# A change to a kernel

A Trainium2 kernel in raw Bass. Each change is traced through the code before it is run; then its result is given, and at the end why.

## The inputs

From the reference program:

~~~python
kernel_name = 'mk_conv_preact_d1_conv_nchw256_r2_ec796a'
_drawn_inputs = setup_inputs
def setup_inputs(seed: int=0):
    np.random.seed(seed)
    _w = jnp.asarray
    def _rec_inputs():
        import jax
        import jax.numpy as jnp
        _gk = jax.random.key(seed)
        x = -0.0002928 + 1 * jax.random.normal(jax.random.fold_in(_gk, 1), (4, 128, 32, 32), jnp.float32)
        return x
    x = _rec_inputs()
    def _L0_conv_setup():
        import jax, jax.numpy as jnp
        import numpy as np
        THRESHOLD = 10.0
        K = 24
        EPS = 1e-09
        BN_EPS = 1e-05
        key = jax.random.key(seed)
        k0, k1, k2, k3 = jax.random.split(key, 4)
        B, C, H, W = (4, 128, 32, 32)
        x = jax.random.normal(k0, (B, C, H, W), jnp.float32)
        fc_w = jax.random.normal(k1, (C, C), jnp.float32) * (1.0 / np.sqrt(C))
        fc_b = jax.random.normal(k2, (C,), jnp.float32) * 0.01
        dist_w = jax.random.normal(k3, (32, C), jnp.float32) * (1.0 / np.sqrt(C))
        bn_gamma = jnp.ones((C,), jnp.float32)
        bn_beta = jnp.zeros((C,), jnp.float32)
        return {'x': x, 'fc_w': fc_w, 'fc_b': fc_b, 'dist_w': dist_w, 'bn_gamma': bn_gamma, 'bn_beta': bn_beta}
    _L0_conv_all = _L0_conv_setup()
    _L0_conv_in = {k: v for k, v in _L0_conv_all.items() if k in ('fc_w', 'fc_b', 'dist_w', 'bn_gamma', 'bn_beta')}
    del _L0_conv_all
    return {'x': x, 'L0_conv_fc_w': _L0_conv_in['fc_w'], 'L0_conv_fc_b': _L0_conv_in['fc_b'], 'L0_conv_dist_w': _L0_conv_in['dist_w'], 'L0_conv_bn_gamma': _L0_conv_in['bn_gamma'], 'L0_conv_bn_beta': _L0_conv_in['bn_beta']}
def setup_inputs(seed=0):
    import zlib
    import numpy as np
    out = dict(_drawn_inputs(seed))
    spreads = {'L0_conv_bn_gamma': (1.0, 0.2), 'L0_conv_bn_beta': (0.0, 0.1)}
    factors = {}
    for name, (base, spread) in spreads.items():
        noise = np.random.default_rng([zlib.crc32(name.encode()), seed]).standard_normal(out[name].shape)
        drawn = base * np.exp(spread * noise) if base else spread * noise
        out[name] = jnp.asarray(drawn.astype(out[name].dtype))
    for name, factor in factors.items():
        out[name] = (out[name] * factor).astype(out[name].dtype)
    return out
~~~

## The kernel

This version passes the check below. Parts that the changes do not touch are left out, as marked.

~~~python
from contextlib import ExitStack
import concourse.bass as bass
from concourse import mybir
from concourse.alu_op_type import AluOpType as ALU
import numpy as np
ACT = mybir.ActivationFunctionType
AX = mybir.AxisListType
F32 = mybir.dt.float32
BF16 = mybir.dt.bfloat16
I32 = mybir.dt.int32
P = 128
B, C, N, E = 4, 128, 1024, 32
TILES = N // P
ALL = B * TILES
HALF = N // 2
TH = TILES // 2
PIECES = 3
NEAREST = 24
CHUNK = 64
CHUNKS = N // CHUNK
GROUP = 4
GN_EPS, BN_EPS, DEG_EPS = 1e-5, 1e-5, 1e-9
assert GN_EPS == BN_EPS
KEYS = 8
HS = TILES
SIGNS = 3
THRS = 4
LAG = 2
AHEAD = 5
X_STEP, EMB_STEP, EMB_FIRST = 3, 6, 1
T_BLOCKS = HALF // (C + 1)
T_BANKS = -(-TILES // T_BLOCKS)
ROWS = E + 2
SECOND = P // 2
LAST_IN = -float(np.nextafter(np.float32(100), np.float32(200))) / 2
FIRST_OUT = -float(np.nextafter(np.float32(-2 * LAST_IN), np.float32(200))) / 2
FULL = N - 2 * NEAREST
UNDER = P * FULL - 0.5
UNDER_BITS = int(np.float32(UNDER).view(np.int32))
KEY_SCALE = float(np.nextafter(np.float32(1), np.float32(0)))
SELF_NOISE = 2.0 ** -11
SELF_MOST = 49.0
LOWEST = -3.0e38
HIGHEST = -1.0e-20
C_GROUP, C_IDENT, C_SQ, C_LR = 0, P, 2 * P, 3 * P
C_ONE = C_LR + 4
C_END = C_ONE + 1
# ... lines 48 to 52 left out
    for row in (0, SECOND):
# ... lines 54 to 59 left out
def halves():
    return [(h, slice(h * HALF, (h + 1) * HALF)) for h in range(2)]
def build(nc, x, fc_wT, fc_b, dist_wide, gamma, beta, const, norm_rows, inv_rows, out):
    ctx = ExitStack()
    with ctx:
        def sb(name, shape, dt=F32):
            return ctx.enter_context(nc.sbuf_tensor(name, shape, dt))
        def ps(name, shape, dt=F32):
            return ctx.enter_context(nc.psum_tensor(name, shape, dt))
        def sem(name):
            return ctx.enter_context(nc.semaphore(name))
# ... lines 71 to 73 left out
        cst = sb("cst", [P, C_END])
# ... lines 75 to 91 left out
        right = sb("right", [P, 2, N])
        nsq = sb("nsq", [P, B, TILES])
        vast = sb("vast", [P, TILES])
        noise = sb("noise", [P, B, TILES])
        x32 = sb("x32", [P, N])
        xr32 = sb("xr32", [P, N])
        xp = sb("xp", [P, 2, TILES, PIECES * C + 1], BF16)
        key = sb("key", [P, KEYS, N])
        cand = sb("cand", [P, 2, CHUNKS, 8])
        cwork = sb("cwork", [P, 2, CHUNKS * 8])
        top = sb("top", [P, 3, 8])
        thr = sb("thr", [P, THRS])
        low = sb("low", [P, THRS])
        least = sb("least", [P, THRS])
        work = sb("work", [P, N])
        sign = sb("sign", [P, SIGNS, N], BF16)
        H = sb("H", [P, HS, N], BF16)
        HT = sb("HT", [P, 2, TILES, N], BF16)
        cs = sb("cs", [P, B, TILES])
        picked = sb("picked", [P, 1])
        rdv = sb("rdv", [P, B, TILES])
# ... lines 113 to 116 left out
        dvb = sb("dvb", [P, 2, N])
# ... lines 118 to 122 left out
        pg = ps("pg", [P, 2, HALF])
        pt = ps("pt", [P, T_BANKS, HALF])
        po = ps("po", [P, 2, HALF])
        misc = ps("misc", [P, HALF])
        names = ("const_in d_in w_in x_in0 x_in1 x_in23 out_done setup ones_cols gstat gmean gdm gvar gsd gscale "
                 "xn0_ready xn_ready filled drained e_sq n_filled l_made r_made norm_out norm_in x_hi x_res x_mid "
                 "x_lo limited signed lowered flagged flag_read clipped key_used h_ready h_used t_scaled t_hi t_res "
                 "t_mid t_lo rdv_ready rdv_out dvb_in spread dvb_made o_ready o_used y_ready step slow_step stats_done bn_sd "
                 "bn_affine silu_done summed filler_set").split()
        s = {n: sem("s_" + n) for n in names}
        ht_in = [sem(f"s_ht_in{t}") for t in range(TILES)]
        def x_cols(b, t, q, wide=C):
            at = q * C + (q > 0)
            return xp[:, b % 2, t, at:at + wide]
        T_GROUPS = [[(0, 3), (3, 1)], [(4, 2), (6, 2)]]
        g_sums = [misc, misc, po[:, 0, :]]
        block = ctx.enter_context(nc.Block())
        first_pairs = [("emb", 0, 0), ("key", 0, 0), ("key", 0, 1), ("x", 0, 0), ("key", 0, 2), ("key", 0, 3),
                       ("key", 0, 4)]
        def pairs_of_step(b, t):
            got = []
            k = b * TILES + t + AHEAD
            if k < ALL:
                got.append(("key", k // TILES, k % TILES))
            if t == X_STEP and b + 1 < B:
                got.append(("x", b + 1, 0))
            if b == 0 and t == EMB_FIRST:
                got.append(("emb", 1, 0))
            if t == EMB_STEP and b + 2 < B:
                got.append(("emb", b + 2, 0))
            return got
        pair = {f: p for p, f in enumerate(first_pairs + [f for b in range(B) for t in range(TILES)
                                                           for f in pairs_of_step(b, t)])}
        GATHER = {}
        for b in range(1, B):
            for t in range(3, TILES):
                GATHER[b, t] = (b - 1, 10 if b == B - 1 and t > 3 else 8)
            if b + 1 < B:
                GATHER[b + 1, 0] = (b - 1, 8)
        def parts(b):
            return [(0, HALF), (HALF, 3 * HALF // 2), (3 * HALF // 2, N)] if b == B - 1 else [(0, HALF), (HALF, N)]
        def out_bank(b, i):
            a, z = parts(b)[i]
            return ([pg[:, 0, :], pg[:, 1, :], misc] if b == B - 1 else [po[:, 0, :], po[:, 1, :]])[i][:, 0:z - a]
        SILUS = [(b, a, z) for b in range(B) for a, z in ([(0, HALF), (HALF, N)] if b == 0 else
                                                          parts(b) if b == B - 1 else [(0, N)])]
        SUMS = [(b, a, z) for b in range(B) for a, z in parts(b)]
        def silus_before(b, z):
            return 1 + [sb == b and sa < z <= sz for sb, sa, sz in SILUS].index(True)
        @block.sync
        def _(sp):
            sp.dma_start(x_sb[:, 0, 0:HALF], x[0, :, 0:HALF]).then_inc(s["x_in0"], 16)
            sp.dma_start(cst[:, :], const).then_inc(s["const_in"], 16)
            sp.wait_ge(s["x_in0"], 32)
            sp.dma_start(x_sb[:, 1, :], x[1]).then_inc(s["x_in1"], 16)
            sp.dma_start(x_sb[:, 2:B, :], x[2:B].rearrange("b c n -> c b n")).then_inc(s["x_in23"], 16)
            def norms_out(b):
                sp.wait_ge(s["r_made"], 2 * (b + 1))
                sp.dma_start(norm_rows[b:b + 1, :], right[E:E + 1, b % 2, :]).then_inc(s["norm_out"], 16)
            def norms_in(b):
                sp.wait_ge(s["norm_out"], 16 * (b + 1))
                sp.dma_start(nsq[:, b, :], norm_rows[b, :].rearrange("(t p) -> p t", p=P),
                             allow_slow_non_contiguous=True).then_inc(s["norm_in"], 16)
            def inverse_out(b):
                sp.wait_ge(s["rdv_ready"], b + 1)
                sp.dma_start(inv_rows[b, :].rearrange("(t p) -> p t", p=P), rdv[:, b, :],
                             allow_slow_non_contiguous=True).then_inc(s["rdv_out"], 16)
            def inverse_in(b):
                if b > 1:
                    sp.wait_ge(s["o_used"], 2 * (b - 1))
                sp.wait_ge(s["rdv_out"], 16 * (b + 1))
                sp.dma_start(dvb[:, b % 2, :], inv_rows[b:b + 1, :].to_broadcast([P, N])).then_inc(s["dvb_in"], 16)
            def transpose(b, t):
                k = b * TILES + t
                if t == 0 and b > 1:
                    sp.wait_ge(s["o_ready"], 2 * (b - 1))
                sp.wait_ge(s["h_ready"], k + 1)
                sp.dma_start_transpose(HT[:, b % 2, :, t * P:(t + 1) * P], H[:, k % HS, :])\
                    .then_inc(ht_in[t], 16)
# ... lines 202 to 204 left out
            norms_in(1)
            for b in range(B):
                for t in range(TILES):
                    transpose(b, t)
                    if b > 0 and t == 0:
                        inverse_in(b - 1)
                    if t == EMB_STEP - 1 and b + 2 < B:
                        norms_out(b + 2)
                    if t == EMB_STEP and b + 2 < B:
                        norms_in(b + 2)
                    if t == TILES - 1 and b < B - 1:
                        inverse_out(b)
            for i, (b, a, z) in enumerate(SUMS):
                sp.wait_ge(s["summed"], i + 1)
                sp.dma_start(out[b, :, a:z], y[:, b, a:z]).then_inc(s["out_done"], 16)
            sp.wait_ge(s["out_done"], 16 * len(SUMS))
        @block.tensor
        def _(pe):
# ... lines 223 to 225 left out
            def group_means(k, a, z):
                pe.wait_ge(s["gstat"], k + 1)
                pe.matmul(g_sums[k][:, 0:z - a], group, gn_mv[:, a:z, 0], start=True, stop=True).then_inc(s["gmean"], 1)
            def group_variances(k, a, z):
                pe.wait_ge(s["gdm"], k + 1)
                pe.matmul(g_sums[k][:, B:B + z - a], group, gn_q[:, a:z], start=True, stop=True).then_inc(s["gvar"], 1)
            def bank_free(p, h):
                if p > 0:
                    pe.wait_ge(s["drained"], 2 * (p - 1) + h + 1)
            def embed(b):
                p = pair["emb", b, 0]
                if b == 0:
                    pe.wait_ge(s["d_in"], 16)
                else:
                    pe.wait_ge(s["xn_ready"], b)
                for h, cols in halves():
                    if b == 0:
                        pe.wait_ge(s["xn0_ready"], h + 1)
                    bank_free(p, h)
                    pe.matmul(pg[:, h, :], dW[:, :], xn[:, b, cols], start=True, stop=False,
                              skip_group_check=True).then_inc(s["filled"], 1)
            def norms(b):
                for h, cols in halves():
                    rows = slice(h * SECOND, h * SECOND + E)
                    pe.wait_ge(s["e_sq"], 2 * b + h + 1)
                    pe.matmul(pg[:, h, :], sqsum[rows, :], esq[rows, cols], start=False, stop=True,
                              skip_group_check=True).then_inc(s["n_filled"], 1)
            def fill_x(b):
                p = pair["x", b, 0]
                if b == 0:
                    pe.wait_ge(s["w_in"], 16 * 4)
                for h, _ in halves():
                    bank_free(p, h)
                    for i in range(TH):
                        n = h * HALF + i * P
                        mm = pe.matmul(pg[:, h, i * C:(i + 1) * C], xn[:, b, n:n + P], wT[:, :], start=True, stop=True,
                                       skip_group_check=True)
                    mm.then_inc(s["filled"], 1)
            def fill_key(b, t):
                p = pair["key", b, t]
                for h, cols in halves():
                    if t == 0:
                        pe.wait_ge(s["r_made"], 2 * b + h + 1)
                        pe.wait_ge(s["l_made"], 2 * b + 1)
                    if t == TH and h == 0:
                        pe.wait_ge(s["l_made"], 2 * b + 2)
                    bank_free(p, h)
                    rows = slice(h * SECOND, h * SECOND + ROWS)
                    pe.matmul(pg[:, h, :], left[rows, b % 2, t * P:(t + 1) * P], right[rows, b % 2, cols],
                              start=True, stop=True).then_inc(s["filled"], 1)
            def flag(k):
                pe.wait_ge(s["lowered"], k + 1)
                if k > 0:
                    pe.wait_ge(s["flag_read"], k)
                pe.matmul(misc[0:1, 0:1], low[:, k % THRS:k % THRS + 1], cst[:, C_ONE:C_ONE + 1], start=True,
                          stop=True).then_inc(s["flagged"], 1)
            def scatter(k):
                b, t = divmod(k, TILES)
                if t == 0:
                    pe.wait_ge(s["x_lo"], 2 * (b + 1))
                    if b == 0:
                        pe.wait_ge(s["ones_cols"], 1)
                    if b > 0:
                        pe.wait_ge(s["t_scaled"], 2 * b)
                pe.wait_ge(s["h_ready"], k + 1)
                for j in range(TILES):
                    lhs = H[:, k % HS, j * P:(j + 1) * P]
                    at = j % T_BLOCKS * (C + 1)
                    for q in range(PIECES):
                        wide = C + 1 if q == 0 else C
                        mm = pe.matmul(pt[:, j // T_BLOCKS, at:at + wide], lhs, x_cols(b, t, q, wide),
                                       start=(t == 0 and j % T_BLOCKS == 0 and q == 0),
                                       stop=(t == TILES - 1 and q == PIECES - 1), skip_group_check=True)
                mm.then_inc(s["h_used"], 1)
            gathered = [0] * B
            def gather(b, n):
                for i in range(gathered[b], gathered[b] + n):
                    part, q, j = i // (PIECES * TILES), i // TILES % PIECES, i % TILES
                    a, z = parts(b)[part]
                    if i == 0:
                        for t in range(TILES):
                            pe.wait_ge(ht_in[t], 16 * (b + 1))
                        if b == B - 1:
                            pe.wait_ge(s["drained"], 2 * len(pair))
                            pe.wait_ge(s["flag_read"], ALL)
                    if q == 0 and j == 0 and 0 < b < B - 1:
                        pe.wait_ge(s["o_used"], 2 * (b - 1) + part + 1)
                    if part == 0 and j % TH == 0:
                        pe.wait_ge(s[("t_hi", "t_mid", "t_lo")[q]], 2 * b + j // TH + 1)
                    mm = pe.matmul(out_bank(b, part), tp[:, b % 2, q, j * C:(j + 1) * C],
                                   HT[:, b % 2, j, a:z], start=(j == 0 and q == 0),
                                   stop=(j == TILES - 1 and q == PIECES - 1), skip_group_check=True)
                    if q == PIECES - 1 and j == TILES - 1:
                        mm.then_inc(s["o_ready"], 1)
                gathered[b] += n
            def spread_inverse(b):
                pe.wait_ge(s["rdv_ready"], b + 1)
                for h in range(2):
                    pe.wait_ge(s["o_used"], 2 * (b - 1) + h + 1)
                    for i in range(TH):
                        t = h * TH + i
                        mm = pe.matmul(po[:, h, i * P:(i + 1) * P], rdv[:, b, t:t + 1].to_broadcast([P, P]), ident,
                                       start=True, stop=True, skip_group_check=True)
                    mm.then_inc(s["spread"], 1)
            def keep_busy(n):
                for i in range(n):
                    pe.matmul(po[:, i % 2, :], filler[:, 0:P], filler[:, :], start=True, stop=True,
                              skip_group_check=True)
            pe.wait_ge(s["filler_set"], 1)
            keep_busy(12)
# ... lines 336 to 346 left out
            fill_key(0, 1)
            keep_busy(2)
            fill_x(0)
            fill_key(0, 2)
            keep_busy(3)
            fill_key(0, 3)
            keep_busy(3)
            fill_key(0, 4)
            keep_busy(3)
            for b in range(B):
                for t in range(TILES):
                    k = b * TILES + t
                    for kind, bb, tt in pairs_of_step(b, t):
                        if kind == "key":
                            fill_key(bb, tt)
                        if kind == "x":
                            fill_x(bb)
                        if kind == "emb":
                            embed(bb)
                    if k == EMB_FIRST:
                        norms(1)
                    if k <= LAG:
                        keep_busy(3)
                    if k > LAG:
                        scatter(k - LAG - 1)
                    if (b, t) in GATHER:
                        gather(*GATHER[b, t])
                    if t == EMB_STEP and b + 2 < B:
                        norms(b + 2)
                    if k > 0:
                        flag(k - 1)
                    if k == 2:
                        group_means(2, 2, B)
                    if k == 3:
                        group_variances(2, 2, B)
            scatter(ALL - 3)
            flag(ALL - 1)
            scatter(ALL - 2)
            scatter(ALL - 1)
            spread_inverse(B - 1)
            gather(B - 1, len(parts(B - 1)) * PIECES * TILES)
        @block.scalar
        def _(act):
# ... lines 390 to 397 left out
            def group_sd(k, a, z):
                act.wait_ge(s["gvar"], k + 1)
                act.activation(gn_sd[:, a:z], g_sums[k][:, B:B + z - a], ACT.Sqrt, bias=eps_col[:, :]).then_inc(s["gsd"], 1)
            def squares(b):
                p = pair["emb", b, 0]
                for h, cols in halves():
                    act.wait_ge(s["filled"], 2 * p + h + 1)
                    act.activation(esq[:, cols], pg[:, h, :], ACT.Square).then_inc(s["e_sq"], 1)
            def operands(b):
                for h, cols in halves():
                    act.wait_ge(s["n_filled"], 2 * b + h + 1)
                    if b > 1:
                        act.wait_ge(s["norm_out"], 16 * (b - 1))
                    act.activation(left[:, b % 2, cols], pg[:, h, :], ACT.Identity, scale=cst[:, C_LR:C_LR + 1],
                                   bias=cst[:, C_LR + 1:C_LR + 2]).then_inc(s["l_made"], 1)
                    if b > 0:
                        act.activation(right[:, b % 2, cols], pg[:, h, :], ACT.Identity, scale=cst[:, C_LR + 2:C_LR + 3],
                                       bias=cst[:, C_LR + 3:C_LR + 4]).then_inc(s["r_made"], 1)
                for h in range(2):
                    act.wait_ge(s["l_made"], 2 * b + h + 1)
                    act.wait_ge(s["r_made"], 2 * b + h + 1)
                    act.sem_inc(s["drained"], 1)
            def drain_x(b):
                p = pair["x", b, 0]
                for h, cols in halves():
                    act.wait_ge(s["filled"], 2 * p + h + 1)
                    if b > 0:
                        act.wait_ge(s["x_lo"], 2 * (b - 1) + h + 1)
                    if b > 1:
                        act.wait_ge(s["h_used"], TILES * (b - 1))
                    act.activation(x32[:, cols], pg[:, h, :], ACT.Copy).then_inc(s["x_hi"], 1)
                    act.wait_ge(s["x_hi"], 4 * b + 2 * h + 1)
                    act.sem_inc(s["drained"], 1)
                    act.activation(x_cols(b, slice(h * TH, (h + 1) * TH), 0),
                                   x32[:, cols].rearrange("p (t c) -> p t c", c=C), ACT.Copy).then_inc(s["x_hi"], 1)
            def x_middle(b):
                for h in range(2):
                    act.wait_ge(s["x_res"], 2 * b + h + 1)
                    act.activation(x_cols(b, slice(h * TH, (h + 1) * TH), 1),
                                   xr32[:, h * HALF:(h + 1) * HALF].rearrange("p (t c) -> p t c", c=C),
                                   ACT.Copy).then_inc(s["x_mid"], 1)
            def drain_key(b, t):
                p = pair["key", b, t]
                k = b * TILES + t
                for h, cols in halves():
                    act.wait_ge(s["filled"], 2 * p + h + 1)
                    if h == 0 and k >= KEYS:
                        act.wait_ge(s["key_used"], k - KEYS + 1)
                    act.activation(key[:, k % KEYS, cols], pg[:, h, :], ACT.Copy).then_inc(s["drained"], 1)
            def mark(k):
                b, t = divmod(k, TILES)
                act.wait_ge(s["limited"], k + 1)
                if k >= SIGNS:
                    act.wait_ge(s["clipped"], k - SIGNS + 1)
                act.activation(sign[:, k % SIGNS, :], key[:, k % KEYS, :], ACT.Sign, scale=-KEY_SCALE,
                               bias=thr[:, k % THRS:k % THRS + 1], accum_out=cs[:, b, t:t + 1]).then_inc(s["signed"], 1)
            def t_high(b):
                for h, cols in halves():
                    act.wait_ge(s["t_scaled"], 2 * b + h + 1)
                    if h == 0 and b > 1:
                        act.wait_ge(s["o_ready"], 2 * (b - 1))
                    act.activation(tp[:, b % 2, 0, cols], t32[:, cols], ACT.Copy).then_inc(s["t_hi"], 1)
            def t_middle(b):
                for h, cols in halves():
                    act.wait_ge(s["t_res"], 2 * b + h + 1)
                    act.activation(tp[:, b % 2, 1, cols], tr32[:, cols], ACT.Copy).then_inc(s["t_mid"], 1)
            def spread_copy(b):
                for h, cols in halves():
                    act.wait_ge(s["spread"], h + 1)
                    act.activation(dvb[:, b % 2, cols], po[:, h, :], ACT.Copy).then_inc(s["dvb_made"], 1)
            group_sd(0, 0, 1)
            squares(0)
            operands(0)
            drain_key(0, 0)
            group_sd(1, 1, 2)
            drain_key(0, 1)
            drain_x(0)
            drain_key(0, 2)
            x_middle(0)
            drain_key(0, 3)
            drain_key(0, 4)
            for b in range(B):
                for t in range(TILES):
                    k = b * TILES + t
                    if k == 4:
                        group_sd(2, 2, B)
                    if k > 0:
                        mark(k - 1)
                    for kind, bb, tt in pairs_of_step(b, t):
                        if kind == "key":
                            drain_key(bb, tt)
                        if kind == "x":
                            drain_x(bb)
                        if kind == "emb":
                            squares(bb)
                            operands(bb)
                    if t == X_STEP + 1 and b + 1 < B:
                        x_middle(b + 1)
                    if b > 0 and t == 2:
                        t_high(b - 1)
                    if b > 0 and t == 3:
                        t_middle(b - 1)
            mark(ALL - 1)
            t_high(B - 1)
            t_middle(B - 1)
            spread_copy(B - 1)
            act.wait_ge(s["stats_done"], 1)
            act.activation(bn_s[:, 0:1], bn_mv[:, 1:2], ACT.Sqrt, bias=eps_col[:, :]).then_inc(s["bn_sd"], 1)
# ... lines 506 to 510 left out
        def _(pool):
            pool.memset(filler[:, :], 1.0).then_inc(s["filler_set"], 1)
            pool.memset(eps_col[:, :], GN_EPS).then_inc(s["setup"], 1)
            def normalise(b):
                pool.tensor_scalar(xn[:, b, :], x_sb[:, b, :], gn_nm[:, b:b + 1], gn_rs[:, b:b + 1],
                                   ALU.add, ALU.mult).then_inc(s["xn_ready"], 1)
            def x_tiles(a, h):
                return a[:, h * HALF:(h + 1) * HALF].rearrange("p (t c) -> p t c", c=C)
            def x_piece(b, h, q):
                return x_cols(b, slice(h * TH, (h + 1) * TH), q)
            def x_residual(b):
                for h in range(2):
                    pool.wait_ge(s["x_hi"], 4 * b + 2 * h + 2)
                    pool.tensor_tensor(x_tiles(xr32, h), x_tiles(x32, h), x_piece(b, h, 0), ALU.subtract)\
                        .then_inc(s["x_res"], 1)
            def x_low(b):
                for h in range(2):
                    pool.wait_ge(s["x_mid"], 2 * b + h + 1)
                    pool.tensor_tensor(x_piece(b, h, 2), x_tiles(xr32, h), x_piece(b, h, 1), ALU.subtract)\
                        .then_inc(s["x_lo"], 1)
            def t_residual(b):
                for h, cols in halves():
                    pool.wait_ge(s["t_hi"], 2 * b + h + 1)
                    pool.tensor_tensor(tr32[:, cols], t32[:, cols], tp[:, b % 2, 0, cols], ALU.subtract)\
                        .then_inc(s["t_res"], 1)
            def t_low(b):
                for h, cols in halves():
                    pool.wait_ge(s["t_mid"], 2 * b + h + 1)
                    pool.tensor_tensor(tp[:, b % 2, 2, cols], tr32[:, cols], tp[:, b % 2, 1, cols], ALU.subtract)\
                        .then_inc(s["t_lo"], 1)
            def residual(b, h):
                pool.wait_ge(s["o_used"], 2 * b + h + 1)
                pool.tensor_tensor(y[:, b, h * HALF:(h + 1) * HALF], prod[:, h, :], xn[:, b, h * HALF:(h + 1) * HALF],
                                   ALU.add).then_inc(s["y_ready"], 1)
            def adjacency(k):
                b, t = divmod(k, TILES)
                pool.wait_ge(s["signed"], k + 1)
                if k >= THRS:
                    pool.wait_ge(s["flagged"], k - THRS + 1)
                pool.tensor_scalar(low[:, k % THRS:k % THRS + 1], cs[:, b, t:t + 1], float(FULL), -float(N), ALU.min,
                                   ALU.max).then_inc(s["lowered"], 1)
                if k >= HS:
                    pool.wait_ge(s["h_used"], k - HS + 1)
                    pool.wait_ge(ht_in[k % HS], 16 * (k // HS))
                pool.tensor_scalar(H[:, k % HS, :], sign[:, k % SIGNS, :], -1.0, -0.5, ALU.add, ALU.mult)\
                    .then_inc(s["clipped"], 1)
# ... lines 557 to 561 left out
            pool.wait_ge(s["const_in"], 16)
            pool.tensor_copy(ident_b[:, :], cst[:, C_IDENT:C_IDENT + P]).then_inc(s["setup"], 1)
            for b in range(B):
                for t in range(TILES):
# ... lines 566 to 568 left out
                    if k == EMB_STEP - 1:
                        pool.wait_ge(s["gscale"], 3)
                        pool.wait_ge(s["x_in23"], 16)
                        normalise(2)
                    if k == EMB_STEP:
                        normalise(3)
                    if t == X_STEP and b + 1 < B:
                        x_residual(b + 1)
                    if t == X_STEP + 1 and b + 1 < B:
                        x_low(b + 1)
                    if b > 0 and t == 2:
                        t_residual(b - 1)
                    if b > 0 and t == 3:
                        t_low(b - 1)
                    if b > 0 and t == 6:
                        residual(b - 1, 0)
                    if b > 1 and t == 1:
                        residual(b - 2, 1)
            adjacency(ALL - 1)
            residual(B - 2, 1)
        @block.vector
        def _(dve):
            chain = [0]
            def signal(ins):
                chain[0] += 1
                ins.then_inc(s["step"], 1)
                return chain[0]
            def link(ins):
                dve.wait_ge(s["step"], signal(ins))
            def group_stats(a, z):
                for b in range(a, z):
                    for h in range(2):
                        ins = dve.bn_stats(gn_stats[:, b, h, :], x_sb[:, b, h * HALF:(h + 1) * HALF])
                return signal(ins)
            def group_moments(a, z):
                for b in range(a, z):
                    ins = dve.bn_aggr(gn_mv[:, b, :], gn_stats[:, b, :, :])
                ins.then_inc(s["gstat"], 1)
            def group_scale(k, a, z):
                dve.wait_ge(s["gmean"], k + 1)
                dve.tensor_tensor(gn_dm[:, a:z], gn_mv[:, a:z, 0], g_sums[k][:, 0:z - a], ALU.subtract)
                link(dve.tensor_scalar(gn_nm[:, a:z], g_sums[k][:, 0:z - a], -1.0, None, ALU.mult))
                link(dve.tensor_tensor(gn_q[:, a:z], gn_dm[:, a:z], gn_dm[:, a:z], ALU.mult))
                dve.tensor_tensor(gn_q[:, a:z], gn_q[:, a:z], gn_mv[:, a:z, 1], ALU.add).then_inc(s["gdm"], 1)
            def group_inverse(k, a, z):
                dve.wait_ge(s["gsd"], k + 1)
                dve.reciprocal(gn_rs[:, a:z], gn_sd[:, a:z]).then_inc(s["gscale"], 1)
            def self_noise(b):
                dve.wait_ge(s["norm_in"], 16 * (b + 1))
                link(dve.tensor_scalar(vast[:, :], nsq[:, b, :], -SELF_MOST / SELF_NOISE, LOWEST, ALU.is_lt, ALU.mult))
                link(dve.scalar_tensor_tensor(noise[:, b, :], nsq[:, b, :], SELF_NOISE, vast[:, :], ALU.mult, ALU.add))
                link(dve.tensor_scalar(noise[:, b, :], noise[:, b, :], HIGHEST, None, ALU.min))
            def candidates(k, chunks):
                if 0 in chunks:
                    dve.wait_ge(s["drained"], 2 * pair["key", k // TILES, k % TILES] + 2)
                for c in chunks:
                    ins = dve.max(cand[:, k % 2, c, :], key[:, k % KEYS, c * CHUNK:(c + 1) * CHUNK])
                if CHUNKS - 1 in chunks:
                    signal(ins)
            def limit(k):
                b, t = divmod(k, TILES)
                def ahead(first, end):
                    if k + 1 < ALL:
                        candidates(k + 1, range(first, end))
# ... lines 633 to 642 left out
                        dve.wait_ge(s["step"], replaced)
                        src = dst
                if k == 0:
                    self_noise(0)
                dve.tensor_scalar(thr[:, k % THRS:k % THRS + 1], top[:, 2, 7:8], LAST_IN, noise[:, b, t:t + 1],
                                  ALU.max, ALU.min).then_inc(s["limited"], 1)
                if k >= LAG:
                    read_flag(k - LAG)
                ahead(10, CHUNKS)
            def read_flag(k):
                dve.wait_ge(s["flagged"], k + 1)
                dve.tensor_copy(least[0:1, k % THRS:k % THRS + 1], misc[0:1, 0:1]).then_inc(s["flag_read"], 1)
            def release(k):
                dve.wait_ge(s["flag_read"], k + 1)
                dve.wait_ge(s["clipped"], k + 1)
                under = dve.value_load(least[0:1, k % THRS:k % THRS + 1].bitcast(I32))
                with dve.If(under < UNDER_BITS):
                    pick(k)
                with dve.Else():
                    dve.nop()
                dve.sem_inc(s["h_ready"], 1)
                dve.sem_inc(s["key_used"], 1)
            def pick(k):
                b, t = divmod(k, TILES)
                keyc = key[:, k % KEYS, :]
                steps = [0]
                def then(ins):
                    steps[0] += 1
                    ins.then_inc(s["slow_step"], 1)
                    dve.wait_ge(s["slow_step"], steps[0])
                then(dve.tensor_scalar(keyc, keyc, 0.0, FIRST_OUT, ALU.min, ALU.max))
                src = keyc
                for r in range(3):
                    then(dve.max(top[:, r, :], src))
                    then(dve.match_replace(work[:, :], top[:, r, :], src, FIRST_OUT))
                    src = work[:, :]
                then(dve.tensor_tensor(H[:, k % HS, :], keyc, work[:, :], ALU.is_gt))
                blk = H[:, k % HS, t * P:(t + 1) * P]
                then(dve.tensor_tensor(blk, blk, ident_b[:, :], ALU.max))
                then(dve.tensor_reduce(picked[:, :], H[:, k % HS, :], AX.X, ALU.add))
                then(dve.tensor_scalar(cs[:, b, t:t + 1], picked[:, :], -2.0, float(N), ALU.mult, ALU.add))
                dve.sem_clear(s["slow_step"])
            def scale_t(b):
                dve.wait_ge(s["h_used"], TILES * (b + 1))
                if b > 0:
                    dve.wait_ge(s["t_lo"], 2 * b)
                full = TILES // T_BLOCKS
                for js, banks, n in ((slice(0, full * T_BLOCKS), slice(0, full), T_BLOCKS),
                                     (slice(full * T_BLOCKS, TILES), slice(full, T_BANKS), TILES - full * T_BLOCKS)):
                    cols = pt[:, banks, C:n * (C + 1):C + 1]
                    ins = dve.tensor_scalar(rde[:, js].rearrange("p (a n) -> p a n", n=n), cols, DEG_EPS, None, ALU.max)
                link(ins)
                link(dve.reciprocal(rde[:, :], rde[:, :]))
                for h, groups in enumerate(T_GROUPS):
                    for j, n in groups:
                        blocks = pt[:, j // T_BLOCKS, j % T_BLOCKS * (C + 1):(j % T_BLOCKS + n) * (C + 1)]
                        ins = dve.tensor_tensor(t32[:, j * C:(j + n) * C].rearrange("p (j c) -> p j c", c=C),
                                                blocks.rearrange("p (j c) -> p j c", c=C + 1)[:, :, 0:C],
                                                rde[:, j:j + n].unsqueeze(2).to_broadcast([P, n, C]), ALU.mult)
                    ins.then_inc(s["t_scaled"], 1)
# ... lines 703 to 711 left out
            def invert_dv(b):
                link(dve.tensor_scalar(rdv[:, b, :], cs[:, b, :], -0.5, N / 2, ALU.mult, ALU.add))
                link(dve.tensor_scalar(rdv[:, b, :], rdv[:, b, :], DEG_EPS, None, ALU.max))
                dve.reciprocal(rdv[:, b, :], rdv[:, b, :]).then_inc(s["rdv_ready"], 1)
            def out_part(b, i):
                a, z = parts(b)[i]
                dve.wait_ge(s["o_ready"], 2 * b + i + 1)
                if b > 0:
                    dve.wait_ge(s["y_ready"], 2 * (b - 1) + a // HALF + 1)
                if b < B - 1:
                    dve.wait_ge(s["dvb_in"], 16 * (b + 1))
                else:
                    dve.wait_ge(s["dvb_made"], a // HALF + 1)
                dve.tensor_tensor(prod[:, a // HALF, a % HALF:a % HALF + z - a],
                                  out_bank(b, i), dvb[:, b % 2, a:z], ALU.mult)\
                    .then_inc(s["o_used"], 1)
            def y_stats(b, h):
                dve.wait_ge(s["y_ready"], 2 * b + h + 1)
                return dve.bn_stats(bn_st[:, 2 * b + h, :], y[:, b, h * HALF:(h + 1) * HALF])
            dve.memset(xp[:, :, :, C:C + 1], 1.0).then_inc(s["ones_cols"], 1)
            dve.wait_ge(s["x_in0"], 32)
            dve.wait_ge(s["step"], group_stats(0, 1))
# ... lines 734 to 751 left out
            for b in range(B):
                for t in range(TILES):
# ... lines 754 to 761 left out
                        dve.wait_ge(s["step"], group_stats(2, B))
                        group_moments(2, B)
                    if k == 2:
                        group_scale(2, 2, B)
                    if k == 4:
                        group_inverse(2, 2, B)
                    if k >= LAG:
                        release(k - LAG)
                    if b > 0 and t == LAG - 1:
                        invert_dv(b - 1)
                    if b > 0 and t == LAG:
                        scale_t(b - 1)
                    if b > 0 and t == 6:
                        out_part(b - 1, 0)
                    if b > 1 and t == 1:
                        out_part(b - 2, 1)
                    if b > 1 and t == 3:
                        y_stats(b - 2, 0)
                        y_stats(b - 2, 1)
            for k in range(ALL - LAG, ALL):
                read_flag(k)
                release(k)
            invert_dv(B - 1)
            out_part(B - 2, 1)
            scale_t(B - 1)
            split_last_t(B - 1)
            for h in range(2):
                y_stats(B - 2, h)
            for i, (a, z) in enumerate(parts(B - 1)):
                out_part(B - 1, i)
                dve.wait_ge(s["o_used"], 2 * (B - 1) + i + 1)
                link(dve.tensor_tensor(y[:, B - 1, a:z], prod[:, a // HALF, a % HALF:a % HALF + z - a],
                                       xn[:, B - 1, a:z], ALU.add))
# ... lines 795 to 809 left out
def kernel(x, L0_conv_fc_w, L0_conv_fc_b, L0_conv_dist_w, L0_conv_bn_gamma, L0_conv_bn_beta):
# ... lines 811 to 825 left out
    args = [nc.dram_tensor(k, a.shape, mybir.dt.from_np(a.dtype), kind="ExternalInput").ap()
            for k, a in arrays.items()]
    out = nc.dram_tensor("out", (B, C, N), F32, kind="ExternalOutput").ap()
    norm_rows = nc.dram_tensor("norm_rows", (B, N), F32, kind="Internal").ap()
    inv_rows = nc.dram_tensor("inv_rows", (B, N), F32, kind="Internal").ap()
# ... lines 831 to 834 left out
~~~

## The check

Each version is built for the chip and then run in the instruction-level simulator with its race detector on. The run must end, and the outputs must be finite and agree with the reference within bounds. A version can fail by a data race, a semaphore race, a deadlock, NaN or inf, wrong values, a read of memory that it has not written, or a refusal by the build. The simulator fills memory that was never written with NaN and refuses most reads of bytes that still belong to an earlier tile.

## Change 1, to the kernel above

~~~diff
--- before.py
+++ after.py
@@ -25,9 +25,12 @@
 HS = TILES
 SIGNS = 3
 THRS = 4
-LAG = 2
-AHEAD = 5
-X_STEP, EMB_STEP, EMB_FIRST = 3, 6, 1
+FLAGS = 4
+XBUFS = 3
+LAG = 3
+AHEAD = 4
+X_STEP, EMB_STEP, EMB_FIRST = 1, 6, 1
+T_STEP = LAG + 1
 T_BLOCKS = HALF // (C + 1)
 T_BANKS = -(-TILES // T_BLOCKS)
 ROWS = E + 2
@@ -95,14 +98,14 @@
         noise = sb("noise", [P, B, TILES])
         x32 = sb("x32", [P, N])
         xr32 = sb("xr32", [P, N])
-        xp = sb("xp", [P, 2, TILES, PIECES * C + 1], BF16)
+        xp = sb("xp", [P, XBUFS, TILES, PIECES * C + 1], BF16)
         key = sb("key", [P, KEYS, N])
         cand = sb("cand", [P, 2, CHUNKS, 8])
         cwork = sb("cwork", [P, 2, CHUNKS * 8])
         top = sb("top", [P, 3, 8])
         thr = sb("thr", [P, THRS])
         low = sb("low", [P, THRS])
-        least = sb("least", [P, THRS])
+        least = sb("least", [P, 1])
         work = sb("work", [P, N])
         sign = sb("sign", [P, SIGNS, N], BF16)
         H = sb("H", [P, HS, N], BF16)
@@ -133,12 +136,17 @@
         ht_in = [sem(f"s_ht_in{t}") for t in range(TILES)]
         def x_cols(b, t, q, wide=C):
             at = q * C + (q > 0)
-            return xp[:, b % 2, t, at:at + wide]
+            return xp[:, b % XBUFS, t, at:at + wide]
         T_GROUPS = [[(0, 3), (3, 1)], [(4, 2), (6, 2)]]
+        def flag_at(k):
+            row = k % FLAGS * (P // FLAGS)
+            return misc[row:row + 1, 0:1]
+        def least_at(k):
+            row = k % FLAGS * (P // FLAGS)
+            return least[row:row + 1, 0:1]
         g_sums = [misc, misc, po[:, 0, :]]
         block = ctx.enter_context(nc.Block())
-        first_pairs = [("emb", 0, 0), ("key", 0, 0), ("key", 0, 1), ("x", 0, 0), ("key", 0, 2), ("key", 0, 3),
-                       ("key", 0, 4)]
+        first_pairs = [("emb", 0, 0), ("key", 0, 0), ("key", 0, 1), ("x", 0, 0), ("key", 0, 2), ("key", 0, 3)]
         def pairs_of_step(b, t):
             got = []
             k = b * TILES + t + AHEAD
@@ -155,15 +163,17 @@
                                                            for f in pairs_of_step(b, t)])}
         GATHER = {}
         for b in range(1, B):
-            for t in range(3, TILES):
-                GATHER[b, t] = (b - 1, 10 if b == B - 1 and t > 3 else 8)
+            for t in range(T_STEP, TILES):
+                GATHER[b, t] = (b - 1, (12, 14, 12, 10)[t - T_STEP] if b == B - 1 else 8)
             if b + 1 < B:
-                GATHER[b + 1, 0] = (b - 1, 8)
+                GATHER[b + 1, 0] = GATHER[b + 1, 1] = (b - 1, 8)
+        RELEASE = {k: [k - LAG] if k >= LAG else [] for k in range(ALL)}
+        RELEASE.update({ALL - 3: [ALL - 6, ALL - 5], ALL - 2: [ALL - 4, ALL - 3], ALL - 1: [ALL - 2], ALL: [ALL - 1]})
         def parts(b):
             return [(0, HALF), (HALF, 3 * HALF // 2), (3 * HALF // 2, N)] if b == B - 1 else [(0, HALF), (HALF, N)]
         def out_bank(b, i):
             a, z = parts(b)[i]
-            return ([pg[:, 0, :], pg[:, 1, :], misc] if b == B - 1 else [po[:, 0, :], po[:, 1, :]])[i][:, 0:z - a]
+            return (pt if b == B - 1 else po)[:, i, 0:z - a]
         SILUS = [(b, a, z) for b in range(B) for a, z in ([(0, HALF), (HALF, N)] if b == 0 else
                                                           parts(b) if b == B - 1 else [(0, N)])]
         SUMS = [(b, a, z) for b in range(B) for a, z in parts(b)]
@@ -208,9 +218,9 @@
                     transpose(b, t)
                     if b > 0 and t == 0:
                         inverse_in(b - 1)
-                    if t == EMB_STEP - 1 and b + 2 < B:
+                    if t == TILES - LAG and b + 2 < B:
                         norms_out(b + 2)
-                    if t == EMB_STEP and b + 2 < B:
+                    if t == TILES - LAG + 1 and b + 2 < B:
                         norms_in(b + 2)
                     if t == TILES - 1 and b < B - 1:
                         inverse_out(b)
@@ -246,7 +256,7 @@
                               skip_group_check=True).then_inc(s["filled"], 1)
             def norms(b):
                 for h, cols in halves():
-                    rows = slice(h * SECOND, h * SECOND + E)
+                    rows = slice(h * SECOND, h * SECOND + E) if b > 0 else slice(0, SECOND)
                     pe.wait_ge(s["e_sq"], 2 * b + h + 1)
                     pe.matmul(pg[:, h, :], sqsum[rows, :], esq[rows, cols], start=False, stop=True,
                               skip_group_check=True).then_inc(s["n_filled"], 1)
@@ -270,14 +280,14 @@
                     if t == TH and h == 0:
                         pe.wait_ge(s["l_made"], 2 * b + 2)
                     bank_free(p, h)
-                    rows = slice(h * SECOND, h * SECOND + ROWS)
+                    rows = slice(h * SECOND, (h + 1) * SECOND)
                     pe.matmul(pg[:, h, :], left[rows, b % 2, t * P:(t + 1) * P], right[rows, b % 2, cols],
                               start=True, stop=True).then_inc(s["filled"], 1)
             def flag(k):
                 pe.wait_ge(s["lowered"], k + 1)
-                if k > 0:
-                    pe.wait_ge(s["flag_read"], k)
-                pe.matmul(misc[0:1, 0:1], low[:, k % THRS:k % THRS + 1], cst[:, C_ONE:C_ONE + 1], start=True,
+                if k >= FLAGS:
+                    pe.wait_ge(s["flag_read"], k - FLAGS + 1)
+                pe.matmul(flag_at(k), low[:, k % THRS:k % THRS + 1], cst[:, C_ONE:C_ONE + 1], start=True,
                           stop=True).then_inc(s["flagged"], 1)
             def scatter(k):
                 b, t = divmod(k, TILES)
@@ -305,9 +315,6 @@
                     if i == 0:
                         for t in range(TILES):
                             pe.wait_ge(ht_in[t], 16 * (b + 1))
-                        if b == B - 1:
-                            pe.wait_ge(s["drained"], 2 * len(pair))
-                            pe.wait_ge(s["flag_read"], ALL)
                     if q == 0 and j == 0 and 0 < b < B - 1:
                         pe.wait_ge(s["o_used"], 2 * (b - 1) + part + 1)
                     if part == 0 and j % TH == 0:
@@ -321,10 +328,10 @@
             def spread_inverse(b):
                 pe.wait_ge(s["rdv_ready"], b + 1)
                 for h in range(2):
-                    pe.wait_ge(s["o_used"], 2 * (b - 1) + h + 1)
+                    pe.wait_ge(s["drained"], 2 * (len(pair) - 1) + h + 1)
                     for i in range(TH):
                         t = h * TH + i
-                        mm = pe.matmul(po[:, h, i * P:(i + 1) * P], rdv[:, b, t:t + 1].to_broadcast([P, P]), ident,
+                        mm = pe.matmul(pg[:, h, i * P:(i + 1) * P], rdv[:, b, t:t + 1].to_broadcast([P, P]), ident,
                                        start=True, stop=True, skip_group_check=True)
                     mm.then_inc(s["spread"], 1)
             def keep_busy(n):
@@ -351,35 +358,35 @@
             keep_busy(3)
             fill_key(0, 3)
             keep_busy(3)
-            fill_key(0, 4)
-            keep_busy(3)
             for b in range(B):
                 for t in range(TILES):
                     k = b * TILES + t
+                    normed = 1 if k == EMB_FIRST + 1 else b + 2 if t == EMB_STEP + 1 and b + 2 < B else 0
+                    if normed:
+                        norms(normed)
                     for kind, bb, tt in pairs_of_step(b, t):
-                        if kind == "key":
+                        if kind == "key" and not normed:
                             fill_key(bb, tt)
+                    for kk in RELEASE[k - 1] if k > 0 else []:
+                        scatter(kk)
+                    for kind, bb, tt in pairs_of_step(b, t):
                         if kind == "x":
                             fill_x(bb)
                         if kind == "emb":
                             embed(bb)
-                    if k == EMB_FIRST:
-                        norms(1)
-                    if k <= LAG:
-                        keep_busy(3)
-                    if k > LAG:
-                        scatter(k - LAG - 1)
+                    if k > 0:
+                        flag(k - 1)
                     if (b, t) in GATHER:
                         gather(*GATHER[b, t])
-                    if t == EMB_STEP and b + 2 < B:
-                        norms(b + 2)
-                    if k > 0:
-                        flag(k - 1)
+                    for kind, bb, tt in pairs_of_step(b, t):
+                        if kind == "key" and normed:
+                            fill_key(bb, tt)
+                    if k < LAG:
+                        keep_busy(3)
                     if k == 2:
                         group_means(2, 2, B)
                     if k == 3:
                         group_variances(2, 2, B)
-            scatter(ALL - 3)
             flag(ALL - 1)
             scatter(ALL - 2)
             scatter(ALL - 1)
@@ -423,8 +430,8 @@
                     act.wait_ge(s["filled"], 2 * p + h + 1)
                     if b > 0:
                         act.wait_ge(s["x_lo"], 2 * (b - 1) + h + 1)
-                    if b > 1:
-                        act.wait_ge(s["h_used"], TILES * (b - 1))
+                    if b >= XBUFS:
+                        act.wait_ge(s["h_used"], TILES * (b - XBUFS + 1))
                     act.activation(x32[:, cols], pg[:, h, :], ACT.Copy).then_inc(s["x_hi"], 1)
                     act.wait_ge(s["x_hi"], 4 * b + 2 * h + 1)
                     act.sem_inc(s["drained"], 1)
@@ -464,7 +471,7 @@
             def spread_copy(b):
                 for h, cols in halves():
                     act.wait_ge(s["spread"], h + 1)
-                    act.activation(dvb[:, b % 2, cols], po[:, h, :], ACT.Copy).then_inc(s["dvb_made"], 1)
+                    act.activation(dvb[:, b % 2, cols], pg[:, h, :], ACT.Copy).then_inc(s["dvb_made"], 1)
             group_sd(0, 0, 1)
             squares(0)
             operands(0)
@@ -475,7 +482,6 @@
             drain_key(0, 2)
             x_middle(0)
             drain_key(0, 3)
-            drain_key(0, 4)
             for b in range(B):
                 for t in range(TILES):
                     k = b * TILES + t
@@ -483,6 +489,14 @@
                         group_sd(2, 2, B)
                     if k > 0:
                         mark(k - 1)
+                    if b > 0 and t == T_STEP:
+                        t_high(b - 1)
+                    if b > 0 and t == T_STEP + 1:
+                        t_middle(b - 1)
+                    if k == EMB_FIRST + 1:
+                        operands(1)
+                    if t == EMB_STEP + 1 and b + 2 < B:
+                        operands(b + 2)
                     for kind, bb, tt in pairs_of_step(b, t):
                         if kind == "key":
                             drain_key(bb, tt)
@@ -490,13 +504,8 @@
                             drain_x(bb)
                         if kind == "emb":
                             squares(bb)
-                            operands(bb)
                     if t == X_STEP + 1 and b + 1 < B:
                         x_middle(b + 1)
-                    if b > 0 and t == 2:
-                        t_high(b - 1)
-                    if b > 0 and t == 3:
-                        t_middle(b - 1)
             mark(ALL - 1)
             t_high(B - 1)
             t_middle(B - 1)
@@ -572,18 +581,19 @@
                         normalise(2)
                     if k == EMB_STEP:
                         normalise(3)
-                    if t == X_STEP and b + 1 < B:
+                    if t == X_STEP + 1 and b + 1 < B:
                         x_residual(b + 1)
-                    if t == X_STEP + 1 and b + 1 < B:
+                    if t == X_STEP + 2 and b + 1 < B:
                         x_low(b + 1)
-                    if b > 0 and t == 2:
+                    if b > 0 and t == T_STEP:
                         t_residual(b - 1)
-                    if b > 0 and t == 3:
+                    if b > 0 and t == T_STEP + 1:
                         t_low(b - 1)
-                    if b > 0 and t == 6:
-                        residual(b - 1, 0)
-                    if b > 1 and t == 1:
+                    if b > 1 and t == 0:
+                        residual(b - 2, 0)
+                    if b > 1 and t == 3:
                         residual(b - 2, 1)
+            residual(B - 2, 0)
             adjacency(ALL - 1)
             residual(B - 2, 1)
         @block.vector
@@ -646,16 +656,16 @@
                     self_noise(0)
                 dve.tensor_scalar(thr[:, k % THRS:k % THRS + 1], top[:, 2, 7:8], LAST_IN, noise[:, b, t:t + 1],
                                   ALU.max, ALU.min).then_inc(s["limited"], 1)
-                if k >= LAG:
-                    read_flag(k - LAG)
+                for kk in RELEASE[k]:
+                    read_flag(kk)
                 ahead(10, CHUNKS)
             def read_flag(k):
                 dve.wait_ge(s["flagged"], k + 1)
-                dve.tensor_copy(least[0:1, k % THRS:k % THRS + 1], misc[0:1, 0:1]).then_inc(s["flag_read"], 1)
+                dve.tensor_copy(least_at(k), flag_at(k)).then_inc(s["flag_read"], 1)
             def release(k):
                 dve.wait_ge(s["flag_read"], k + 1)
                 dve.wait_ge(s["clipped"], k + 1)
-                under = dve.value_load(least[0:1, k % THRS:k % THRS + 1].bitcast(I32))
+                under = dve.value_load(least_at(k).bitcast(I32))
                 with dve.If(under < UNDER_BITS):
                     pick(k)
                 with dve.Else():
@@ -765,20 +775,20 @@
                         group_scale(2, 2, B)
                     if k == 4:
                         group_inverse(2, 2, B)
-                    if k >= LAG:
-                        release(k - LAG)
+                    for kk in RELEASE[k]:
+                        release(kk)
                     if b > 0 and t == LAG - 1:
                         invert_dv(b - 1)
                     if b > 0 and t == LAG:
                         scale_t(b - 1)
-                    if b > 0 and t == 6:
+                    if b > 0 and t == TILES - 1:
                         out_part(b - 1, 0)
-                    if b > 1 and t == 1:
+                    if b > 1 and t == 2:
                         out_part(b - 2, 1)
-                    if b > 1 and t == 3:
+                    if b > 1 and t == 5:
                         y_stats(b - 2, 0)
                         y_stats(b - 2, 1)
-            for k in range(ALL - LAG, ALL):
+            for k in RELEASE[ALL]:
                 read_flag(k)
                 release(k)
             invert_dv(B - 1)
~~~

### Trace

1. The hunks in order:
   - Constants: LAG 3, AHEAD 4, X_STEP 1, T_STEP 4, FLAGS 4, XBUFS 3.
   - `xp` gets three slots and `least` becomes [P,1]. `flag_at`/`least_at` use rows 0, 32, 64, 96.
   - `first_pairs` loses key 4. RELEASE is a new table, and GATHER gets new entries.
   - The last batch's `out_bank` moves to `pt`, and the spread moves from `po` to `pg`.
   - SP norm steps stay 5 and 6, now in terms of LAG.
   - `norms(0)` and `fill_key` contract 64 rows.
   - `flag` waits four back. `gather` drops its `drained` and `flag_read` waits.
   - The PE step order changes. `norms` and `operands` move one step after `embed` and `squares`.
   - `drain_x` waits by XBUFS. The t-stage, residual, out_part and y_stats steps shift.

2. RELEASE. For k=3..28 it is [k-3], ending at 25. Then 29:[26,27], 30:[28,29], 31:[30], 32:[31]. Every index 0..31 appears once, in order. PE scatters RELEASE[k-1] for k up to 31, ending at 29, and then scatters 30 and 31 after the loop.

3. Does the doubled release lock? `limit(30)` reads flags 28 and 29. `flag(29)` is in PE step 30, behind scatters 26 and 27, which `release` supplied in DVE step 29. `flag(29)` needs mark(29), hence limit(29), which is earlier on DVE. Step 31 has the same form. It closes.

4. Pair order. Step k=1 yields key 5, x 1, emb 1. ACT drains key 5, drains x 1, squares 1, then runs `operands(1)` at k=2 before key 6. PE runs `norms(1)` at the head of k=2 and `fill_key(0,6)` after `flag(1)`. At t=7 the only pair is a key, so `drained` still counts pairs in order. No other fill writes `pg` between `embed` (start=True, stop=False) and `norms`. `embed` ends before ACT `squares` by `filled`, and `norms` waits `e_sq`.

5. Is `xn[:, 1]` ready for `fill_x(1)`? `fill_x` has no `xn_ready` wait. Formerly it ran at k=3, after `embed(1)` had waited. Now it runs at k=1, before `embed(1)`. Its only printed wait is `bank_free`, on key 5's `drained`. On ACT that drain follows `x_middle(0)`, which waits `x_res`. The printed Pool loop calls only `x_residual(b + 1)`, so batch 0's call is in an unseen line, as is `normalise(1)`. If Pool issues `normalise(1)` before `x_residual(0)`, the chain Pool → `x_res` → ACT → `drained` → PE orders the read, given Pool's in-order completion. If it comes after, nothing printed orders it. This stays an open risk. Batches 2 and 3 are safe: `embed(2)` at k=6 precedes `fill_x(2)` at k=9, and `embed(3)` at k=14 precedes `fill_x(3)` at k=17.

6. X buffers. `drain_x(3)` reuses slot 0 after `h_used` >= 8. `scatter(7)` is in PE step 11 and the drain is at 17. x32 reuse at k=1 is covered by the `x_lo` wait on batch 0. The residual at t=2 and low at t=3 follow `x_hi` and `x_mid` from ACT steps 1 and 2. The ones memset spans every slot of `xp`.

7. Flags. `flag(4)` waits `flag_read` >= 1, which is the read of flag 0 in the same quadrant. In general slot k-4 is read at count k-3. PE may write quadrant 1 of `misc` while DVE reads quadrant 0. The Trainium skill's PSUM page makes the collision unit bank × quadrant, so this is allowed. A start flag clears only that quadrant's bits. Output starts of 0/32/64/96 are the column tile positions in the TensorE page. The copy to `least` keeps the same row, and `release` waits `flag_read` before its load.

8. Steps t=3..7.
   - `scale_t(b-1)` at t=3 needs `h_used` 8b. `scatter(8b-1)` is in PE step 8b+3, fed by `release` at 8b+2.
   - `scatter(8b)` at PE t=4 waits `t_scaled`.
   - `gather` takes 8 at t=4..7 and at the next batch's t=0,1, which is 48. In the last batch 12+14+12+10 = 48.
   - At (3,4), i=8..11 waits `t_mid`. ACT reaches it in step 29 after mark(28), which needs limit(28) and clip 25. Neither needs PE past `flag(27)`, and that was issued before the gather.

9. Output chain.
   - Part 0 is ready after i=23, in PE (b,6). `out_part(b-1,0)` is at t=7.
   - `out_part(1,0)` at (2,7) waits `y_ready` 1, from `residual(0,0)` at (2,0). `out_part(1,1)` at (3,2) waits the residual at (2,3).
   - `out_part(2,0)` at (3,7) waits count 3, from Pool (3,0). After the loop `residual(2,0)` waits `o_used` 5, which DVE gives in step 31 before needing `adjacency(31)`.
   - Gather of batch 1 overwrites `po` only after `o_used` 1 and 2.
   - SP's transpose of batch 2 waits `o_ready` 2, supplied in PE (2,1).

10. Last batch in `pt`. T_BLOCKS is 3, so there are three banks. Bank 0 holds blocks 0-2, which DVE read for half 0. `t_hi` >= 7 follows `t_scaled` 7, so those reads are complete. Before part 1, j=4 has waited `t_hi` 8, after all scale reads of banks 1 and 2. The removed waits guarded `pg` and `misc`, which gather no longer uses. `split_last_t` is left out, and its need of `pt` is not visible.

11. Spread. It waits for the last key's two drains, then writes `pg`. ACT writes dvb slot 1 after `rdv_ready` 4, which DVE signals after `out_part(1,1)`, the old reader of that slot. It closes.

12. 64-row contractions. `left` is written over all 128 partitions by `operands`, and so is `right` for b>0. `right` slot 0 for batch 0 and the zeros in the constant rows are in left-out lines. Rows 34-63 contribute nothing if their scales and biases are zero. `squares` writes every row of `esq`, so no unwritten byte is read there.

13. Space. `xp` grows from 12320 to 18480 bytes per partition and `least` shrinks by 12. The other allocations include large unseen buffers, so the total cannot be formed. A refusal for space is possible and unproven.

14. No printed cycle, stale slot or wrong count was found. The riskiest new access is `fill_x(1)` on `xn`, covered by the `x_res` wait in `x_middle(0)` if the unseen Pool order is as in step 5. A race there ranks first among the faults, then the space limit, then nonzero pad rows. The forecast is a pass with moderate confidence.

Verdict before the run: it passes the check (chance of passing: 66 in 100).

### Result

The version passed the check. It also gave the right result on a Trainium2 chip.

## Why change 1 passed

A near version failed with a data race:

~~~text
PsumBankConflict: PSUM bank conflict (core 0): PE WRITE(po) and the earlier DVE READ(po) both use PSUM bank 5, partitions 0-31, and nothing orders them: the earlier instruction is DVE instruction #114 and engine PE is only synchronized with DVE instructions through #106.
Prior Instruction I-2493 : DVE TensorScalarPtr out=[dt.float32@gn_nm_set+2:[[4, 128], [1, 2]]] in=[dt.float32@po_set:[[1024, 128], [1, 2]], -1] op0=AluOpType.mult reverse0=False op1=AluOpType.bypass reverse1=False apply_transpose=False is_tensor_scalar_addr=False is_scalar_tensor_tensor=False is_tensor_tensor_scan=False negate_second_output=False  update:S[s_step]++1
[cut]
~~~

From that version to this one:

~~~diff
--- before.py
+++ after.py
@@ -382,5 +382,5 @@
                         if kind == "key" and normed:
                             fill_key(bb, tt)
-                    if k <= LAG:
+                    if k < LAG:
                         keep_busy(3)
                     if k == 2:
~~~

The line that most easily could have broken is the filler loop's guard. `keep_busy` writes both banks of `po` with no wait. `g_sums[2]` is `po[:, 0, :]`, which DVE reads in `group_scale(2, 2, B)` for `gn_dm` and `gn_nm`.

With `LAG = 2`, `if k <= LAG` stopped the fillers at k=2, before `group_means(2, 2, B)` in the same PE step. Change 1 raises `LAG` to 3 and writes `if k < LAG`, so the last filler stays at k=2. At k=3 PE's next write to `po` is `group_variances`, which waits `gdm` >= 3. DVE raises that only after the linked `gn_nm` read.

The near version kept `k <= LAG`. Its `keep_busy(3)` at k=3 follows the means and precedes that `gdm` wait. The message names this pair: PE WRITE(po) against the DVE `TensorScalarPtr` with output `gn_nm`, both on PSUM bank 5, with PE synchronized only through DVE #106 while the read is #114. The rule is the checker's: accesses to one bank and quadrant by two engines must be ordered. The Trainium skill's PSUM page agrees, and besides a collision the filler could overwrite the means before DVE reads them. The near version on a chip: not run.

The trace in hindsight. The forecast was right. No step tested the filler against `po`. Step 1 noted LAG 3 and a changed PE order, but `keep_busy`'s guard and `g_sums[2]` were never followed, so the pass was reached without closing the risk that the near version shows.

Step 9 is false in one place: "Part 0 is ready after i=23, in PE (b,6)". For b=3 the counts 12 and 14 cover i=0..25, so i=23 falls in (3,5); `out_part(2,0)` is still safe.

Steps 5, 10, 12 and 13 rested partly on left-out lines. The pass leaves no failure from the order of `normalise(1)`, the pad rows, `split_last_t` or space.

To carry over. When a lag constant changes, re-evaluate every guard that uses it, dummy matmuls included: find the last trip on which an unwaited filler writes a PSUM bank and check that it precedes the bank's borrowed use, or that a wait covers the other engine's read.
